# A change to a kernel

A Trainium2 kernel in Tile for eight cores. Each change is traced through the code before it is run; then its result is given, and at the end why.

## The inputs

From the reference program:

~~~python
kernel_name = 'mk_rec_standalone_d1_rec_r8_16dac0'
~~~

The reference program's inputs, by name, type and shape, before any split over the cores:

~~~text
r_keys: bfloat16 [512, 1024, 64]
r_queries: bfloat16 [512, 64]
L0_rec_W_att: bfloat16 [64, 64]
L0_rec_gru_Wx: bfloat16 [64, 192]
L0_rec_gru_Wh: bfloat16 [64, 192]
L0_rec_gru_b_in: bfloat16 [192]
L0_rec_gru_b_rec: bfloat16 [192]
L0_rec_agru_Wx: bfloat16 [64, 128]
L0_rec_agru_Wh: bfloat16 [64, 128]
L0_rec_agru_b: bfloat16 [128]
~~~

## The kernel

This version passes the check below.

~~~python
from concourse import bass, mybir
from concourse.masks import make_identity
from concourse.kernels.custom_comms.mesh import tile_mesh_allgather_device
A = mybir.AluOpType
F = mybir.ActivationFunctionType
BF = mybir.dt.bfloat16
F16 = mybir.dt.float16
F32 = mybir.dt.float32
AX = mybir.AxisListType
T = 1024
L = 76
NCH = 12
NSTEP = 188
GC = 6
SB = 4
TAIL = 28
GN = GC * 32
PAIRS = 32
TOL = 2.0 ** -7
NEVAL = 3
NSAMP = 64
NB = 4
def input_shard_spec():
    s = ("core_a", "core_b", "hbm")
    return {"r_keys": (s, None, None), "r_queries": (s, None)}
def kernel(tc, ins, outs):
    nc = tc.nc
    keys = ins["r_keys"]
    with tc.sbuf_pool(name="const", bufs=1) as cp, tc.sbuf_pool(name="gall", bufs=1) as gp:
        def bd(name, src, ngate, q):
            t = cp.tile([128, ngate, 128], BF, name=name)
            nc.vector.memset(t[:], 0.0)
            v = src[:, :].rearrange("e (g u) -> e g u", g=ngate)
            q.dma_start(out=t[0:64, :, 0:64], in_=v)
            q.dma_start(out=t[64:128, :, 64:128], in_=v)
            return t
        G = gp.tile([128, T, 32], F16, name="G")
        mm = nc.tensor.matmul
        kw = dict(skip_group_check=True)
        ET = mybir.EngineType
        sc_pool = tc.psum_pool(name="scp", bufs=1)
        sc = sc_pool.__enter__().tile([128, T], F32, name="sc")
        with (
            tc.sbuf_pool(name="xp", bufs=1) as xp,
            tc.sbuf_pool(name="stg", bufs=3) as stg,
            tc.sbuf_pool(name="wk", bufs=2) as wk,
            tc.psum_pool(name="psg", bufs=1) as psg,
        ):
            identb = cp.tile([128, 128], BF, name="identb")
            make_identity(nc, identb[:])
            WX = bd("WX", ins["L0_rec_gru_Wx"], 3, nc.scalar)
            WH = bd("WH", ins["L0_rec_gru_Wh"], 3, nc.scalar)
            def bias(name, src, ngate, q):
                t = cp.tile([128, ngate], BF, name=name)
                v = src[:].rearrange("(g u) -> u g", g=ngate)
                with nc.allow_non_contiguous_dma("a few bias values"):
                    for h in range(2):
                        q.dma_start(out=t[h * 64:(h + 1) * 64, :], in_=v)
                return t
            brow = cp.tile([128, 128], BF, name="brow")
            ones = cp.tile([128, GN], BF, name="ones")
            nc.vector.memset(brow[:], 0.0)
            nc.vector.memset(ones[:], 1.0)
            b_h = ins["L0_rec_gru_b_in"][128:192].rearrange("(o h u) -> o h u", o=1, h=1)
            nc.gpsimd.dma_start(out=brow[0:1, :].rearrange("o (h u) -> o h u", h=2), in_=b_h.broadcast_to([1, 2, 64]))
            bin_ = bias("bin", ins["L0_rec_gru_b_in"], 3, nc.scalar)
            brec = bias("brec", ins["L0_rec_gru_b_rec"], 3, nc.gpsimd)
            X = xp.tile([128, T, 32], BF, name="X")
            kmain = keys[:, 0:NCH * L, :].rearrange("(h i) (k s) e -> k h i s e", h=2, k=NCH)
            ktail = keys[:, NCH * L:T, :].rearrange("(h i) (v u) e -> v h i u e", h=2, v=4)
            sts = {}
            runs = [0] + list(range(SB, L, 2 * SB)) + [L]
            run_of = [n for n in range(len(runs) - 1) for _ in range(runs[n], runs[n + 1])]
            def early(st):
                return st[:, 0:SB].rearrange("p s h e -> p (s h e)").rearrange("p (h s e) -> p h s e", h=2, s=SB)
            def load_x(n, queues):
                lo, hi = runs[n], runs[n + 1]
                sts[n] = []
                for kg in range(NCH // 4):
                    st = stg.tile([128, 2 * SB, 2, 64], BF, name=f"st{kg}")
                    if n == 0:
                        for k4 in range(4):
                            queues[(kg * 4 + k4) % len(queues)].dma_start(
                                out=early(st)[k4 * 32:(k4 + 1) * 32], in_=kmain[kg * 4 + k4, :, :, lo:hi].rearrange("h i s e -> i h s e")
                            )
                        sts[n].append(st)
                        continue
                    for k4 in range(4):
                        for h in range(2):
                            queues[(kg * 8 + k4 * 2 + h) % len(queues)].dma_start(out=st[k4 * 32:(k4 + 1) * 32, 0:hi - lo, h, :], in_=kmain[kg * 4 + k4, h, :, lo:hi])
                    sts[n].append(st)
            def load_tail():
                sts["t"] = stg.tile([128, TAIL, 2, 64], BF, name="stt", bufs=1)
                for v in range(4):
                    for h in range(2):
                        nc.sync.dma_start(out=sts["t"][v * 32:(v + 1) * 32, :, h, :], in_=ktail[v, h])
            load_x(0, [nc.sync, nc.gpsimd])
            ident = cp.tile([128, 128], F16, name="ident")
            nc.vector.tensor_copy(out=ident[:], in_=identb[:])
            bzr = cp.tile([128, 2], F32, name="bzr")
            brh = cp.tile([128, 1], F32, name="brh")
            ab = cp.tile([128, 2], F32, name="ab")
            QW = cp.tile([128, PAIRS + 1, 64], F16, name="QW")
            a16 = cp.tile([64, T], F16, name="a16")
            om32 = cp.tile([64, T], F32, name="om32")
            sel = cp.tile([64, NB, 128], F16, name="sel")
            nc.gpsimd.tensor_copy(
                out=sel[:].rearrange("b i (h u) -> b i h u", h=2),
                in_=ident[0:64, 0:64].rearrange("b (h i) -> b i h", h=2)[:, 0:NB, :].unsqueeze(3).broadcast_to([64, NB, 2, 64]),
            )
            nc.vector.memset(QW[:], 0.0)
            warm = cp.tile([128, 1], F32, name="warm")
            nc.vector.memset(warm[:], 0.0)
            nc.scalar.activation(out=warm[:], in_=warm[:], func=F.Sigmoid)
            nc.vector.tensor_tensor(out=bzr[:], in0=bin_[:, 0:2], in1=brec[:, 0:2], op=A.add)
            nc.vector.tensor_copy(out=brh[:], in_=brec[:, 2:3])
            def late_consts():
                pt = sc[:, 384:512]
                nc.vector.tensor_copy(out=ab[:], in_=abias[:])
                mm(pt[0:64, 0:64], lhsT=wq[:, 0:64], rhs=identb[0:64, 0:64], start=True, stop=True)
                mm(pt[0:64, 64:128], lhsT=wq[:, 64:128], rhs=identb[0:64, 0:64], start=True, stop=True)
                yield
                wT = cp.tile([64, 128], BF, name="wT")
                qT = cp.tile([64, 64], BF, name="qT")
                nc.vector.tensor_copy(out=wT[:, 0:64], in_=pt[0:64, 0:64])
                nc.vector.tensor_copy(out=wT[:, 64:128], in_=pt[0:64, 0:64])
                nc.vector.tensor_copy(out=qT[:], in_=pt[0:64, 64:128])
                yield
                mm(pt[:, 0:64], lhsT=wT[:], rhs=qT[:], start=True, stop=True)
                yield
                for h in range(2):
                    dst = QW[h * 64:(h + 1) * 64].rearrange("p i b -> p (i b)")
                    nc.vector.tensor_copy(out=dst[:, h * 32:h * 32 + 65 * 31 + 1:65], in_=pt[h * 64:(h + 1) * 64, h * 32:h * 32 + 32])
                    yield
            def tx(s, kg):
                if s < SB:
                    for h in range(2):
                        mm(sc[h * 64:h * 64 + 64, s % 2 * 512 + kg * 128:s % 2 * 512 + (kg + 1) * 128], lhsT=early(sts[0][kg])[:, h, s, :], rhs=identb[:], start=True, stop=True)
                    return
                if s < L:
                    src = sts[run_of[s]][kg][:, s - runs[run_of[s]]].rearrange("p h e -> p (h e)")
                elif s < L + TAIL and kg == 0:
                    src = sts["t"][:, s - L].rearrange("p h e -> p (h e)")
                else:
                    return
                mm(sc[:, s % 2 * 512 + kg * 128:s % 2 * 512 + (kg + 1) * 128], lhsT=src, rhs=identb[:], start=True, stop=True)
            def xout(s):
                n, t0, step = (NCH, s, L) if s < L else (4, NCH * L + s - L, TAIL)
                nc.scalar.copy(out=X[:, t0:t0 + (n - 1) * step + 1:step, :], in_=sc[:, s % 2 * 512:s % 2 * 512 + n * 32].rearrange("p (k i) -> p k i", i=32))
            def feed(s):
                if s < L and s in runs and run_of[s] + 2 < len(runs) - 1:
                    load_x(run_of[s] + 2, [nc.sync])
                if s == 8:
                    load_tail()
            def cols(t, g, j):
                t0 = L * GC * g + j
                return t[:, t0:t0 + (GC - 1) * L + 1:L, :]
            def v3(t):
                return t[:].rearrange("p (k i) -> p k i", i=32)
            S = {}
            def new(pool, nm, g, j, dt=F16):
                t = pool.tile([128, GN], dt, name=f"{nm}{g}")
                S[nm, g, j] = t
                return t
            for g in range(2):
                nc.vector.memset(new(wk, "p", g, -1)[:], 0.0)
                nc.vector.memset(new(wk, "zg", g, -1)[:], 0.0)
                t = new(wk, "gi", g, -1)
                nc.vector.memset(t[:], 0.0)
                S["g", g, -1] = v3(t)
            def rx(g, j):
                t = new(psg, "pr", g, j, F32)
                mm(v3(t), lhsT=WX[:, 1, :], rhs=cols(X, g, j), start=True, stop=False, **kw)
            def zx(g, j):
                t = new(psg, "pz", g, j, F32)
                mm(v3(t), lhsT=WX[:, 0, :], rhs=cols(X, g, j), start=True, stop=False, **kw)
            def rzg(g, j):
                mm(S["pr", g, j][:], lhsT=WH[:, 1, :], rhs=S["zg", g, j - 1][:], start=False, stop=False, **kw)
            def rp(g, j):
                mm(S["pr", g, j][:], lhsT=WH[:, 1, :], rhs=S["p", g, j - 1][:], start=False, stop=True, **kw)
            def sx(g, j):
                t = S["pb", g, j] = psg.tile([128, 2, 256], F32, name=f"pb{g}")
                mm(t[:, 1, 0:GN], lhsT=brow[:], rhs=ones[:], start=True, stop=False, **kw)
                mm(t[:, 1, 0:GN].rearrange("p (k i) -> p k i", i=32), lhsT=WX[:, 2, :], rhs=cols(X, g, j), start=False, stop=False, **kw)
            def rhg(g, j):
                mm(S["pb", g, j][:, 0, 0:GN].rearrange("p (k i) -> p k i", i=32), lhsT=WH[:, 2, :], rhs=S["g", g, j - 1], start=False, stop=True, **kw)
            def zgm(g, j):
                mm(v3(S["pz", g, j]), lhsT=WH[:, 0, :], rhs=S["g", g, j - 1], start=False, stop=True, **kw)
            def gg(g, j):
                if j == 0:
                    return
                dst = S["g", g, j - 1] = cols(G, g, j - 1)
                if j == NSTEP:
                    dst = v3(S["end"][g])
                nc.vector.tensor_tensor(out=dst, in0=v3(S["zg", g, j - 1]), in1=v3(S["p", g, j - 1]), op=A.add)
            def r(g, j):
                nc.scalar.activation(out=new(wk, "r", g, j)[:], in_=S["pr", g, j][:], func=F.Sigmoid, bias=bzr[:, 1:2])
            def z(g, j):
                nc.scalar.activation(out=new(wk, "z", g, j)[:], in_=S["pz", g, j][:], func=F.Sigmoid, bias=bzr[:, 0:1])
            def m1(g, j):
                nc.vector.scalar_tensor_tensor(out=new(wk, "m", g, j)[:], in0=S["pb", g, j][:, 0, 0:GN], scalar=brh[:], in1=S["r", g, j][:], op0=A.add, op1=A.mult)
            def im(g, j):
                mm(S["pb", g, j][:, 1, 0:GN], lhsT=ident[:], rhs=S["m", g, j][:], start=False, stop=True, **kw)
            def zn(g, j):
                nc.vector.tensor_scalar(out=new(wk, "zn", g, j)[:], in0=S["z", g, j][:], scalar1=-1.0, scalar2=1.0, op0=A.mult, op1=A.add)
            def zg(g, j):
                nc.gpsimd.tensor_tensor(out=v3(new(wk, "zg", g, j)), in0=v3(S["z", g, j]), in1=S["g", g, j - 1], op=A.mult)
            def p(g, j):
                nc.vector.scalar_tensor_tensor(out=new(wk, "p", g, j)[:], in0=S["pb", g, j][:, 1, 0:GN], scalar=0.0, in1=S["zn", g, j][:], op0=A.max, op1=A.mult)
            period = [
                (p, 0, 0), (xout, 0, 0), (im, 1, 1), (zg, 1, 1), (rx, 1, 2), (zn, 1, 1), (rzg, 0, 1), (rp, 0, 1), (gg, 0, 1), (sx, 0, 1),
                (p, 1, 1), (r, 0, 1), (zgm, 0, 1), (rhg, 0, 1), (rzg, 1, 2), (z, 0, 1), (rp, 1, 2), (gg, 1, 2), (zx, 1, 2), (sx, 1, 2),
                (m1, 0, 1), (r, 1, 2), (rhg, 1, 2), (zg, 0, 1), (zgm, 1, 2), (zn, 0, 1), (zx, 0, 2), (im, 0, 1), (m1, 1, 2), (z, 1, 2),
                (tx, 0, 0), (tx, 2, 0), (rx, 0, 2), (tx, 1, 0),
            ]
            PF = 2
            dg = gp.tile([128, NCH - 1, 32], F16, name="dg")
            dd = gp.tile([128, NCH - 1, 32], F32, name="dd")
            S["end"] = [gp.tile([128, GN], F16, name=f"end{g}") for g in range(2)]
            load_x(1, [nc.sync])
            AX_ = bd("AWX", ins["L0_rec_agru_Wx"], 2, nc.sync)
            AH = bd("AWH", ins["L0_rec_agru_Wh"], 2, nc.sync)
            abias = bias("abias", ins["L0_rec_agru_b"], 2, nc.sync)
            wq = cp.tile([64, 128], BF, name="wq")
            nc.sync.dma_start(out=wq[:, 0:64], in_=ins["L0_rec_W_att"][:, :])
            nc.sync.dma_start(out=wq[:, 64:128], in_=ins["r_queries"][:, :])
            late = late_consts()
            pieces = [
                (0, 112, 1, 114), (112, 20, 6, 134), (568, 20, 6, 134), (132, 24, 5, 158), (512, 24, 6, 158), (968, 24, 1, 158),
                (156, 32, 5, NSTEP + 2), (536, 32, 6, NSTEP + 2), (992, 32, 1, NSTEP + 2),
            ]
            todo = [(i,) + pc for pc in pieces for i in range(PAIRS)]
            def logit(m):
                if todo and m >= todo[0][4]:
                    i, t0, n, nk, _ = todo.pop(0)
                    o, v = (sc[:, t0:t0 + n], G[:, t0:t0 + n, i]) if nk == 1 else (
                        sc[:, t0:t0 + nk * L].rearrange("b (k j) -> b k j", j=L)[:, :, 0:n],
                        G[:, t0:t0 + nk * L, i].rearrange("p (k j) -> p k j", j=L)[:, :, 0:n],
                    )
                    mm(o, lhsT=QW[:, i:i + 2, :].rearrange("p i b -> p (i b)"), rhs=v, start=i == 0, stop=i == PAIRS - 1, **kw)
            with tc.manual_schedule(engines={ET.PE, ET.Activation, ET.DVE, ET.Pool}):
                for s in range(PF):
                    feed(s)
                    for kg in range(3):
                        tx(s, kg)
                    if s + 1 < PF:
                        xout(s)
                for m in range(-2, NSTEP + 2):
                    s = m + 2 + PF
                    feed(s)
                    if m >= 24:
                        next(late, None)
                    for op, g, o in period:
                        j = m + o
                        if op is tx:
                            if s < L + TAIL:
                                tx(s, g)
                            logit(m)
                        elif op is xout:
                            if s - 1 < L + TAIL:
                                xout(s - 1)
                        elif 0 <= j < NSTEP or (op is gg and j == NSTEP):
                            op(g, j)
            for g in range(2):
                n = GC - g
                t0 = g * GC * L + NSTEP - 1
                nc.gpsimd.tensor_tensor(
                    out=dg[:, g * GC:g * GC + n, :], in0=v3(S["end"][g])[:, 0:n, :], in1=G[:, t0:t0 + (n - 1) * L + 1:L, :], op=A.subtract
                )
            nc.gpsimd.tensor_tensor(out=dd[:], in0=dg[:], in1=dg[:], op=A.mult)
            for g in range(2):
                nc.vector.tensor_copy(out=cols(G, g, NSTEP - 1), in_=v3(S["end"][g]))
            while todo:
                logit(NSTEP + 2)
        def gs(i, half):
            return G[:, half * 512:(half + 1) * 512, i]
        HT = cp.tile([128, PAIRS], BF, name="HT")
        with tc.tile_pool(name="dr", bufs=1, space=bass.MemoryType.DRAM) as dr:
            aD = dr.tile([2, PAIRS, T], F16, name="aD")
            oD = dr.tile([2, PAIRS, T], F32, name="oD")
            def softmax(lg):
                with tc.sbuf_pool(name="att", bufs=1) as at:
                    mx = at.tile([64, 1], F32, name="mx")
                    sm = at.tile([64, 1], F32, name="sm")
                    rs = at.tile([64, 1], F32, name="rs")
                    ex = at.tile([64, 1024], F32, name="ex")
                    nc.vector.reduce_max(out=mx[:], in_=lg[0:64, :], axis=AX.X)
                    nc.vector.tensor_scalar(out=mx[:], in0=mx[:], scalar1=-1.0, scalar2=None, op0=A.mult)
                    nc.scalar.activation(out=ex[:], in_=lg[0:64, :], func=F.Exp, bias=mx[:], accum_out=sm[:])
                    nc.vector.reciprocal(out=rs[:], in_=sm[:])
                    nc.scalar.activation(out=warm[0:64, :], in_=sm[:], func=F.Sigmoid)
                    nc.vector.tensor_scalar(out=a16[:], in0=ex[:], scalar1=rs[:], scalar2=None, op0=A.mult)
                    nc.sync.dma_start(out=aD[:, :, :].rearrange("h i t -> (h i) t"), in_=a16[:])
                    nc.vector.tensor_scalar(out=om32[:], in0=a16[:], scalar1=-1.0, scalar2=1.0, op0=A.mult, op1=A.add)
                    nc.sync.dma_start(out=oD[:, :, :].rearrange("h i t -> (h i) t"), in_=om32[:])
            softmax(sc)
            sc_pool.__exit__(None, None, None)
            mags = cp.tile([128, 4], F32, name="mags")
            nc.vector.reduce_max(out=mags[:, 0:1], in_=dd[:].rearrange("p k i -> p (k i)"), axis=AX.X)
            ge = cp.tile([128, 2], F32, name="ge")
            for g in range(2):
                nc.vector.reduce_max(out=ge[:, g:g + 1], in_=S["end"][g][:], axis=AX.X, apply_absolute_value=True)
            nc.vector.reduce_max(out=mags[:, 1:2], in_=ge[:], axis=AX.X)
            nc.vector.tensor_tensor(out=mags[:, 1:2], in0=mags[:, 1:2], in1=mags[:, 1:2], op=A.mult)
            acc = cp.tile([128, NSAMP], F32, name="acc")
            def fixed_point(neval):
                nc.vector.memset(acc[:], 0.0)
                with (
                    tc.sbuf_pool(name="ab", bufs=2) as pa_,
                    tc.sbuf_pool(name="kk", bufs=1) as kp,
                    tc.sbuf_pool(name="tmp", bufs=3) as tp,
                    tc.psum_pool(name="aps2", bufs=1) as ps,
                ):
                    K = [[kp.tile([128, T + 1], F16, name=f"k{l}_{n}") for n in range(4)] for l in range(NB)]
                    for l in range(NB):
                        for n in range(4):
                            nc.vector.memset(K[l][n][:, 0:1], 0.0)
                    al, om = {}, {}
                    def load_a(i):
                        al[i] = pa_.tile([128, T], F16, name=f"al{i % NB}")
                        om[i] = pa_.tile([128, T], F32, name=f"om{i % NB}")
                        if i < NB:
                            return
                        for h in range(2):
                            hp = slice(h * 64, h * 64 + 64)
                            nc.sync.dma_start(out=al[i][hp], in_=aD[h, i:i + 1, :].broadcast_to([64, T]))
                            nc.sync.dma_start(out=om[i][hp], in_=oD[h, i:i + 1, :].broadcast_to([64, T]))
                    blocks, per = PAIRS // NB, NB * neval
                    keyed = [(-1.0 + l / NB, l, 0) for l in range(NB)]
                    for blk in range(blocks - 2):
                        for e in range(per):
                            keyed.append((blk * per + e, blk * NB + e % NB, 1 + e // NB))
                        for l in range(NB):
                            keyed.append((blk * per + 2.5 * (l + 1) + 0.25, (blk + 1) * NB + l, 0))
                    seq = [(i, ev) for _, i, ev in sorted(keyed)]
                    a0, b0 = PAIRS - 2 * NB, PAIRS - NB
                    seq += [u for l in range(NB) for u in ((a0 + l, 1), (b0 + l, 0))]
                    for ev in range(1, neval):
                        seq += [u for l in range(NB) for u in ((b0 + l, ev), (a0 + l, ev + 1))]
                    seq += [(b0 + l, neval) for l in range(NB)]
                    U = [{} for _ in seq]
                    halves = [slice(0, 512), slice(512, 1024)]
                    def kbuf(i, ev):
                        return K[i % NB][(i // NB % 2) * 2 + ev % 2]
                    def s_spread(n):
                        t = ps.tile([128, T], F32, name="pC" if n % 2 else "pR")
                        for hs in halves:
                            mm(t[:, hs], lhsT=sel[:, n, :], rhs=a16[:, hs], start=True, stop=True)
                        nc.scalar.copy(out=al[n][:], in_=t[:])
                        nc.scalar.activation(out=om[n][:], in_=t[:], func=F.Copy, scale=-1.0, bias=1.0)
                    def s_load(n):
                        i, ev = seq[n]
                        if ev == 1 and i + NB < PAIRS:
                            load_a(i + NB)
                    def s_R(n):
                        i, ev = seq[n]
                        if ev:
                            t = U[n]["R"] = ps.tile([128, T], F32, name="pR")
                            for half, hs in enumerate(halves):
                                mm(t[:, hs], lhsT=AX_[:, 0, :], rhs=gs(i, half), start=True, stop=False)
                            for hs in halves:
                                mm(t[:, hs], lhsT=AH[:, 0, :], rhs=kbuf(i, ev - 1)[:, hs], start=False, stop=True)
                    def s_C(n):
                        i, ev = seq[n]
                        if ev:
                            t = U[n]["C"] = ps.tile([128, T], F32, name="pC")
                            for hs in halves:
                                mm(t[:, hs], lhsT=AH[:, 1, :], rhs=kbuf(i, ev - 1)[:, hs], start=True, stop=True)
                    def s_rc(n):
                        if seq[n][1]:
                            t = U[n]["rc"] = tp.tile([128, T], F16, name="rc", bufs=2)
                            nc.scalar.copy(out=t[:], in_=U[n]["C"][:])
                    def s_r(n):
                        if seq[n][1]:
                            t = U[n]["r"] = tp.tile([128, T], F16, name="ar", bufs=2)
                            nc.scalar.activation(out=t[:], in_=U[n]["R"][:], func=F.Sigmoid, bias=ab[:, 0:1])
                    def s_m(n):
                        if seq[n][1]:
                            t = U[n]["m"] = tp.tile([128, T], F16, name="am", bufs=2)
                            nc.vector.tensor_tensor(out=t[:], in0=U[n]["rc"][:], in1=U[n]["r"][:], op=A.mult)
                    def s_X(n):
                        i, ev = seq[n]
                        t = U[n]["S"] = ps.tile([128, T], F32, name="pS", bufs=2)
                        for half, hs in enumerate(halves):
                            mm(t[:, hs], lhsT=AX_[:, 1, :], rhs=gs(i, half), start=True, stop=ev == 0)
                        if ev:
                            for hs in halves:
                                mm(t[:, hs], lhsT=ident[:], rhs=U[n]["m"][:, hs], start=False, stop=True)
                    def s_c(n):
                        t = U[n]["c"] = tp.tile([128, T], F16, name="ac")
                        nc.scalar.activation(out=t[:], in_=U[n]["S"][:], func=F.Relu, bias=ab[:, 1:2])
                    def s_p(n):
                        t = U[n]["p"] = tp.tile([128, T], F16, name="apc")
                        nc.gpsimd.tensor_tensor(out=t[:], in0=U[n]["c"][:], in1=al[seq[n][0]][:], op=A.mult)
                    def s_scan(n):
                        i, ev = seq[n]
                        nc.vector.tensor_tensor_scan(
                            out=kbuf(i, ev)[:, 1:T + 1], data0=om[i][:], data1=U[n]["p"][:], initial=0.0, op0=A.mult, op1=A.add
                        )
                        U[n] = {}
                    def s_out(n):
                        i, ev = seq[n]
                        if ev == neval:
                            kn, ko = kbuf(i, ev), kbuf(i, ev - 1)
                            nc.gpsimd.tensor_copy(out=HT[:, i:i + 1], in_=kn[:, T:T + 1])
                            d = tp.tile([128, NSAMP], F16, name="d")
                            sl = slice(T // NSAMP, T + 1, T // NSAMP)
                            nc.gpsimd.tensor_tensor(out=d[:], in0=kn[:, sl], in1=ko[:, sl], op=A.subtract)
                            t = U[n]["dd"] = tp.tile([128, NSAMP], F32, name="dd")
                            nc.gpsimd.tensor_tensor(out=t[:], in0=d[:], in1=d[:], op=A.mult)
                    def s_watch(n):
                        if seq[n][1] == neval:
                            nc.vector.tensor_tensor(out=acc[:], in0=acc[:], in1=U[n]["dd"][:], op=A.max)
                    stages = [
                        (s_load, 0), (s_R, 0), (s_rc, 0), (s_m, 1), (s_scan, 3), (s_C, -1), (s_c, 2), (s_r, 0),
                        (s_X, 1), (s_p, 2), (s_out, 4), (s_watch, 5),
                    ]
                    for l in range(NB):
                        load_a(l)
                    with tc.manual_schedule(engines={ET.PE, ET.Activation, ET.DVE, ET.Pool}):
                        for n in range(-2, NB):
                            if n >= 0:
                                s_spread(n)
                                s_p(n)
                                s_scan(n)
                            if n + 2 < NB:
                                s_X(n + 2)
                                s_c(n + 2)
                        for n in range(NB - 1, len(seq) + 5):
                            for st, lag in stages:
                                if NB <= n - lag < len(seq):
                                    st(n - lag)
            fixed_point(NEVAL)
            flag = cp.tile([1, 1], mybir.dt.int32, name="flag")
            def judge():
                with tc.psum_pool(name="chp", bufs=1) as chp, tc.sbuf_pool(name="chs", bufs=1) as chs:
                    nc.vector.reduce_max(out=mags[:, 2:3], in_=acc[:], axis=AX.X)
                    nc.vector.reduce_max(out=mags[:, 3:4], in_=HT[:], axis=AX.X, apply_absolute_value=True)
                    nc.vector.tensor_tensor(out=mags[:, 3:4], in0=mags[:, 3:4], in1=mags[:, 3:4], op=A.mult)
                    m16 = chs.tile([128, 4], BF, name="m16")
                    nc.vector.tensor_copy(out=m16[:], in_=mags[:])
                    pm = chp.tile([1, 4, 128], F32, name="pm")
                    for q in range(4):
                        mm(pm[:, q, :], lhsT=m16[:, q:q + 1], rhs=identb[:], start=True, stop=True)
                    mg = chs.tile([1, 4], F32, name="mg")
                    nc.vector.reduce_max(out=mg[:], in_=pm[:], axis=AX.X)
                    ok = chs.tile([1, 2], F32, name="ok")
                    nc.vector.scalar_tensor_tensor(out=ok[:], in0=mg[:, 1:4:2], scalar=TOL * TOL, in1=mg[:, 0:3:2], op0=A.mult, op1=A.is_ge)
                    nc.vector.tensor_scalar(out=ok[:], in0=ok[:], scalar1=-1.0, scalar2=1.0, op0=A.mult, op1=A.add)
                    nc.vector.scalar_tensor_tensor(out=flag[:], in0=ok[:, 0:1], scalar=2.0, in1=ok[:, 1:2], op0=A.mult, op1=A.add)
                return nc.values_load(flag[0:1, 0:1], min_val=0, max_val=3)
            with tc.If(judge() >= 1):
                fixed_point(2 * NEVAL)
                with tc.If(judge() >= 1):
                    UF = 8
                    with tc.sbuf_pool(name="fs", bufs=1) as fs, tc.psum_pool(name="fp", bufs=1) as fp:
                        gst = fs.tile([128, 32], F16, name="gst")
                        nc.vector.memset(gst[:], 0.0)
                        with tc.For_i(0, T, UF) as t0:
                            st = fs.tile([64, UF, 64], BF, name="fst")
                            nc.sync.dma_start(out=st[:], in_=keys[:, bass.ds(t0, UF), :])
                            px = fp.tile([128, UF, 32], F32, name="px")
                            for u in range(UF):
                                for h in range(2):
                                    hb = slice(h * 32, h * 32 + 32)
                                    mm(px[h * 64:(h + 1) * 64, u, :], lhsT=st[hb, u, :], rhs=identb[hb, hb], start=True, stop=True)
                            xs = fs.tile([128, UF, 32], BF, name="fx")
                            nc.vector.tensor_copy(out=xs[:], in_=px[:])
                            gb = fs.tile([128, UF, 32], F16, name="gb")
                            for u in range(UF):
                                gp_ = gst[:] if u == 0 else gb[:, u - 1, :]
                                pg = [fp.tile([128, 32], F32, name=f"pg{q}") for q in range(4)]
                                mm(pg[3][:], lhsT=brow[:], rhs=ones[:, 0:32], start=True, stop=False)
                                for q, wx, wh in ((0, 0, 0), (1, 1, 1), (2, None, 2), (3, 2, None)):
                                    if wx is not None:
                                        mm(pg[q][:], lhsT=WX[:, wx, :], rhs=xs[:, u, :], start=q < 2, stop=False)
                                    if wh is not None:
                                        mm(pg[q][:], lhsT=WH[:, wh, :], rhs=gp_, start=wx is None, stop=True)
                                z, r, m, zn, zg, p = [fs.tile([128, 32], F16, name=f"f{nm}") for nm in ("z", "r", "m", "zn", "zg", "p")]
                                nc.scalar.activation(out=z[:], in_=pg[0][:], func=F.Sigmoid, bias=bzr[:, 0:1])
                                nc.scalar.activation(out=r[:], in_=pg[1][:], func=F.Sigmoid, bias=bzr[:, 1:2])
                                nc.vector.scalar_tensor_tensor(out=m[:], in0=pg[2][:], scalar=brh[:], in1=r[:], op0=A.add, op1=A.mult)
                                mm(pg[3][:], lhsT=ident[:], rhs=m[:], start=False, stop=True)
                                nc.vector.tensor_scalar(out=zn[:], in0=z[:], scalar1=-1.0, scalar2=1.0, op0=A.mult, op1=A.add)
                                nc.vector.tensor_tensor(out=zg[:], in0=z[:], in1=gp_, op=A.mult)
                                nc.vector.scalar_tensor_tensor(out=p[:], in0=pg[3][:], scalar=0.0, in1=zn[:], op0=A.max, op1=A.mult)
                                nc.vector.tensor_tensor(out=gb[:, u, :], in0=zg[:], in1=p[:], op=A.add)
                            nc.vector.tensor_copy(out=gst[:], in_=gb[:, UF - 1, :])
                            nc.vector.tensor_copy(out=G[:, bass.ds(t0, UF), :], in_=gb[:])
                    with tc.psum_pool(name="aps", bufs=1) as aps:
                        lg = aps.tile([128, T], F32, name="lg")
                        for half in range(2):
                            for i in range(PAIRS):
                                mm(lg[:, half * 512:(half + 1) * 512], lhsT=QW[:, i:i + 2, :].rearrange("p i b -> p (i b)"), rhs=gs(i, half), start=i == 0, stop=i == PAIRS - 1)
                        softmax(lg)
                    with tc.sbuf_pool(name="fs2", bufs=1) as fs, tc.psum_pool(name="fp2", bufs=1) as fp:
                        hst = fs.tile([128, 32], F16, name="hst")
                        nc.vector.memset(hst[:], 0.0)
                        with tc.For_i(0, T, UF) as t0:
                            a8 = fs.tile([128, 32, UF], F16, name="a8")
                            o8 = fs.tile([128, 32, UF], F32, name="o8")
                            for h in range(2):
                                hp = slice(h * 64, h * 64 + 64)
                                with nc.allow_non_contiguous_dma("a few steps of each row"):
                                    nc.sync.dma_start(out=a8[hp], in_=aD[h:h + 1, :, bass.ds(t0, UF)].broadcast_to([64, 32, UF]))
                                    nc.sync.dma_start(out=o8[hp], in_=oD[h:h + 1, :, bass.ds(t0, UF)].broadcast_to([64, 32, UF]))
                            gb = fs.tile([128, UF, 32], F16, name="gb2")
                            nc.vector.tensor_copy(out=gb[:], in_=G[:, bass.ds(t0, UF), :])
                            for u in range(UF):
                                pr, pc, pq = [fp.tile([128, 32], F32, name=f"h{q}") for q in range(3)]
                                mm(pr[:], lhsT=AX_[:, 0, :], rhs=gb[:, u, :], start=True, stop=False)
                                mm(pr[:], lhsT=AH[:, 0, :], rhs=hst[:], start=False, stop=True)
                                mm(pc[:], lhsT=AH[:, 1, :], rhs=hst[:], start=True, stop=True)
                                mm(pq[:], lhsT=AX_[:, 1, :], rhs=gb[:, u, :], start=True, stop=False)
                                r, m, c, ac, oh = [fs.tile([128, 32], F16, name=f"g{nm}") for nm in ("r", "m", "c", "a", "o")]
                                nc.scalar.activation(out=r[:], in_=pr[:], func=F.Sigmoid, bias=ab[:, 0:1])
                                nc.vector.tensor_tensor(out=m[:], in0=pc[:], in1=r[:], op=A.mult)
                                mm(pq[:], lhsT=ident[:], rhs=m[:], start=False, stop=True)
                                nc.scalar.activation(out=c[:], in_=pq[:], func=F.Relu, bias=ab[:, 1:2])
                                nc.vector.tensor_tensor(out=ac[:], in0=c[:], in1=a8[:, :, u], op=A.mult)
                                nc.vector.tensor_tensor(out=oh[:], in0=hst[:], in1=o8[:, :, u], op=A.mult)
                                nc.vector.tensor_tensor(out=hst[:], in0=oh[:], in1=ac[:], op=A.add)
                        nc.vector.tensor_copy(out=HT[:], in_=hst[:])
        with tc.sbuf_pool(name="op", bufs=1) as op, tc.psum_pool(name="ops", bufs=1) as ops:
            every = op.tile([128, 8, PAIRS], BF, name="every")
            tile_mesh_allgather_device(tc, every[:], HT[:], "R p f -> S p R f", replica_groups=[list(range(8))])
            res = op.tile([128, 2, 128], BF, name="res")
            for R in range(2):
                po = ops.tile([128, 128], BF, name=f"po{R}")
                nc.tensor.transpose(po[:], every[:, R * 4:R * 4 + 4, :], identb[:])
                nc.vector.tensor_copy(out=res[:, R, :], in_=po[:])
                ov = outs[0][:, :].rearrange("(R r h i) u -> R r i h u", R=2, r=4, h=2)
                for r4 in range(4):
                    (nc.sync if r4 % 2 else nc.scalar).dma_start(out=ov[R, r4], in_=res[r4 * 32:(r4 + 1) * 32, R, :].rearrange("p (h u) -> p h u", h=2))
~~~

## The check

Each version is built for the chip and then run in the instruction-level simulator with its race detector on. The run must end, and the outputs must be finite and agree with the reference within bounds. A version can fail by a data race, a semaphore race, a deadlock, NaN or inf, wrong values, a read of memory that it has not written, or a refusal by the build. The simulator fills memory that was never written with NaN and refuses most reads of bytes that still belong to an earlier tile. Tile gives a tile its slot at its first write; tiles of one tag take their slots in the order in which the code first writes them, while other ready work may be reordered; a deadlock over slots is found when the kernel is built.

## Change 1, to the kernel above

~~~diff
--- before.py
+++ after.py
@@ -190,8 +190,6 @@
                 if j == 0:
                     return
                 dst = S["g", g, j - 1] = cols(G, g, j - 1)
-                if j == NSTEP:
-                    dst = v3(S["end"][g])
                 nc.vector.tensor_tensor(out=dst, in0=v3(S["zg", g, j - 1]), in1=v3(S["p", g, j - 1]), op=A.add)
             def r(g, j):
                 nc.scalar.activation(out=new(wk, "r", g, j)[:], in_=S["pr", g, j][:], func=F.Sigmoid, bias=bzr[:, 1:2])
@@ -216,7 +214,10 @@
             PF = 2
             dg = gp.tile([128, NCH - 1, 32], F16, name="dg")
             dd = gp.tile([128, NCH - 1, 32], F32, name="dd")
-            S["end"] = [gp.tile([128, GN], F16, name=f"end{g}") for g in range(2)]
+            met = gp.tile([128, NCH - 1, 32], F16, name="met")
+            def joint(g):
+                n, t0 = GC - g, g * GC * L + NSTEP - 1
+                return slice(g * GC, g * GC + n), G[:, t0:t0 + (n - 1) * L + 1:L, :]
             load_x(1, [nc.sync])
             AX_ = bd("AWX", ins["L0_rec_agru_Wx"], 2, nc.sync)
             AH = bd("AWH", ins["L0_rec_agru_Wh"], 2, nc.sync)
@@ -250,6 +251,9 @@
                     feed(s)
                     if m >= 24:
                         next(late, None)
+                    if m in (120, 124):
+                        ks_, v = joint((m - 120) // 4)
+                        nc.gpsimd.tensor_copy(out=met[:, ks_, :], in_=v)
                     for op, g, o in period:
                         j = m + o
                         if op is tx:
@@ -262,14 +266,9 @@
                         elif 0 <= j < NSTEP or (op is gg and j == NSTEP):
                             op(g, j)
             for g in range(2):
-                n = GC - g
-                t0 = g * GC * L + NSTEP - 1
-                nc.gpsimd.tensor_tensor(
-                    out=dg[:, g * GC:g * GC + n, :], in0=v3(S["end"][g])[:, 0:n, :], in1=G[:, t0:t0 + (n - 1) * L + 1:L, :], op=A.subtract
-                )
+                ks_, v = joint(g)
+                nc.gpsimd.tensor_tensor(out=dg[:, ks_, :], in0=v, in1=met[:, ks_, :], op=A.subtract)
             nc.gpsimd.tensor_tensor(out=dd[:], in0=dg[:], in1=dg[:], op=A.mult)
-            for g in range(2):
-                nc.vector.tensor_copy(out=cols(G, g, NSTEP - 1), in_=v3(S["end"][g]))
             while todo:
                 logit(NSTEP + 2)
         def gs(i, half):
@@ -297,12 +296,9 @@
             sc_pool.__exit__(None, None, None)
             mags = cp.tile([128, 4], F32, name="mags")
             nc.vector.reduce_max(out=mags[:, 0:1], in_=dd[:].rearrange("p k i -> p (k i)"), axis=AX.X)
-            ge = cp.tile([128, 2], F32, name="ge")
-            for g in range(2):
-                nc.vector.reduce_max(out=ge[:, g:g + 1], in_=S["end"][g][:], axis=AX.X, apply_absolute_value=True)
-            nc.vector.reduce_max(out=mags[:, 1:2], in_=ge[:], axis=AX.X)
+            nc.vector.reduce_max(out=mags[:, 1:2], in_=met[:].rearrange("p k i -> p (k i)"), axis=AX.X, apply_absolute_value=True)
             nc.vector.tensor_tensor(out=mags[:, 1:2], in0=mags[:, 1:2], in1=mags[:, 1:2], op=A.mult)
-            acc = cp.tile([128, NSAMP], F32, name="acc")
+            acc = cp.tile([128, NB, NSAMP], F16, name="acc")
             def fixed_point(neval):
                 nc.vector.memset(acc[:], 0.0)
                 with (
@@ -338,7 +334,7 @@
                     for ev in range(1, neval):
                         seq += [u for l in range(NB) for u in ((b0 + l, ev), (a0 + l, ev + 1))]
                     seq += [(b0 + l, neval) for l in range(NB)]
-                    U = [{} for _ in seq]
+                    U, far = [{} for _ in seq], {}
                     halves = [slice(0, 512), slice(512, 1024)]
                     def kbuf(i, ev):
                         return K[i % NB][(i // NB % 2) * 2 + ev % 2]
@@ -406,11 +402,12 @@
                             d = tp.tile([128, NSAMP], F16, name="d")
                             sl = slice(T // NSAMP, T + 1, T // NSAMP)
                             nc.gpsimd.tensor_tensor(out=d[:], in0=kn[:, sl], in1=ko[:, sl], op=A.subtract)
-                            t = U[n]["dd"] = tp.tile([128, NSAMP], F32, name="dd")
-                            nc.gpsimd.tensor_tensor(out=t[:], in0=d[:], in1=d[:], op=A.mult)
+                            if i % NB == 0:
+                                far["t"] = tp.tile([128, NB, NSAMP], F16, name="dd", bufs=2)
+                            nc.gpsimd.tensor_tensor(out=far["t"][:, i % NB, :], in0=d[:], in1=d[:], op=A.mult)
                     def s_watch(n):
-                        if seq[n][1] == neval:
-                            nc.vector.tensor_tensor(out=acc[:], in0=acc[:], in1=U[n]["dd"][:], op=A.max)
+                        if seq[n][1] == neval and seq[n][0] % NB == NB - 1:
+                            nc.vector.tensor_tensor(out=acc[:], in0=acc[:], in1=far["t"][:], op=A.max)
                     stages = [
                         (s_load, 0), (s_R, 0), (s_rc, 0), (s_m, 1), (s_scan, 3), (s_C, -1), (s_c, 2), (s_r, 0),
                         (s_X, 1), (s_p, 2), (s_out, 4), (s_watch, 5),
@@ -434,7 +431,7 @@
             flag = cp.tile([1, 1], mybir.dt.int32, name="flag")
             def judge():
                 with tc.psum_pool(name="chp", bufs=1) as chp, tc.sbuf_pool(name="chs", bufs=1) as chs:
-                    nc.vector.reduce_max(out=mags[:, 2:3], in_=acc[:], axis=AX.X)
+                    nc.vector.reduce_max(out=mags[:, 2:3], in_=acc[:].rearrange("p l t -> p (l t)"), axis=AX.X)
                     nc.vector.reduce_max(out=mags[:, 3:4], in_=HT[:], axis=AX.X, apply_absolute_value=True)
                     nc.vector.tensor_tensor(out=mags[:, 3:4], in0=mags[:, 3:4], in1=mags[:, 3:4], op=A.mult)
                     m16 = chs.tile([128, 4], BF, name="m16")
~~~

### Trace

1. The hunks in order.
 - `gg`: at j == NSTEP it now writes `cols(G, g, 187)` instead of `S["end"][g]`.
 - New tile `met` [128, 11, 32] F16 in `gp`, and helper `joint(g)`; the `end0`/`end1` tiles go.
 - Inside the manual schedule, a Pool `tensor_copy` of a G slice into `met` at m = 120 and m = 124.
 - After the loop, `dg` = G slice minus `met`; the two copies from `end` into G go.
 - `mags[:, 1:2]` comes from `met`; `ge` goes; `acc` becomes [128, 4, 64] F16.
 - `far` dictionary; tag `dd` becomes [128, 4, 64] F16 with bufs=2, one tile per block of four pairs; `s_watch` fires only for the last pair of a block and reads all of `far["t"]`.
 - `judge` flattens `acc` before its reduction.

2. `met` indices. `joint(0)`: n = 6, t0 = 187, positions 187, 263, ..., 567, slice 0:6. `joint(1)`: n = 5, t0 = 643, positions 643 to 947, slice 6:11. Both stay in T = 1024 and fill all 11 rows of `met`. m = 120 gives argument 0, and m = 124 gives (4)//4 = 1.

3. Does G at m = 120 hold the value the old code compared with? Position k·76 + 187 equals chunk k+1 at step 111 and chunk k+2 at step 35. The later of these is step 111, written by `gg` with j = 112: at m = 111 for group 0 (offset 1) and m = 110 for group 1 (offset 2). Position 567 belongs to chunk 6, group 1, step 111 (456 + 111); position 947 is chunk 11, step 111 (836 + 111). By m = 120 all are written, and nothing writes them again before j = 188. The old `dg` read the same step-111 values after the loop, so the subtraction has the same operands.

4. Does the direct write to G at j = 188 disturb a reader? For step 111 of the next chunk the readers were `zgm`, `rhg` and `zg`, near m = 112. The logit pieces due at 114, 134 and 158 cover offsets 0–111, 112–131 and 132–155 modulo the strides; the offset 187 + 76k lies only in the pieces starting at 156, 536 and 992, due at 190. The loop ends at m = 189, so those run in `while todo`, after the write. Among the chunks, position 1023 is written only by chunk 11 step 187, through `cols(G, 1, 187)` = 643 + 5·76 = 1023. The `met` copy precedes the overwrite in program order, and Tile tracks the write-after-read on G.

5. Legality. The added Pool copies are SBUF to SBUF, F16, with partitions in dim 0; GpSimd does not touch PSUM here. Each core reads its own partitions, so the Trainium skill's GPSIMD warning about cross-core partitions does not arise. The reduction of `met` gives F32 `mags`. `S["end"]` has no remaining user. `acc` and the `dd` operands are all [128, 4, 64] F16. Space changes by under a kilobyte.

6. The magnitude in `mags[:, 1:2]` now covers 11 joints instead of 12 chunk ends; the values are of one kind, so the guard changes only slightly. F16 squares can lose small values, which affects only the flag, not the outputs directly.

7. `dd` tiles in the first blocks. Is `far["t"]` the right tile when `s_watch` reads it? The sequence `keyed` for block 0 with neval = 3 and per = 12: ev 3 has keys 8, 9, 10, 11 for l = 0..3, with the next block's ev 0 of l = 3 at 10.25. The units are (0,3), (1,3), (2,3), (7,0), (3,3). `s_out` of (0,3) allocates the tile, and the later three fill rows 1, 2, 3. `s_watch` for (3,3) runs one tick after its `s_out`. On that tick `s_out` handles the following unit, which is block 1's (4,1) or an ev-0 unit by its key, not an ev-3 unit, so `far["t"]` still names block 0's tile. All four rows are written.

8. A middle block, blk = 3: ev-3 keys are 44..47 and the next ev-3 key is 56. The same separation holds. Slots alternate between two buffers, each freed after its `s_watch`.

9. The tail. Here a0 = 24 and b0 = 28. For ev = 2 the code emits `((b0 + l, ev), (a0 + l, ev + 1))`: (28,2), (24,3), (29,2), (25,3), (30,2), (26,3), (31,2), (27,3). Then `seq += [(b0 + l, neval) for l in range(NB)]` appends (28,3), (29,3), (30,3), (31,3). So (27,3), the last of block 6, is immediately followed by (28,3), the first of block 7. Call their indices q and q+1.

10. The tick n = q + 5. `stages` lists `(s_out, 4), (s_watch, 5)` in that order. `s_out(q + 1)` runs first: i = 28, i % 4 == 0, so `far["t"] = tp.tile(...)` replaces block 6's tile, and row 0 of the new tile is written. Then `s_watch(q)`: seq[q] = (27, 3), 27 % 4 == 3, so it executes `in1=far["t"][:]`, which now names block 7's tile. Rows 1, 2 and 3 of that tile are written only by `s_out(q+2)`, `(q+3)` and `(q+4)`, on later ticks. The old code kept the tile in `U[n]["dd"]`, bound to the unit; the new name is shared.

11. What do those bytes hold? Tag `dd` has bufs=2. Blocks 0..7 take slots 0,1,0,1,0,1,0,1, so block 7 lands in the slot of block 5, whose `s_watch` is long done. Row 0 was just written by the new tile; the other 3 × 64 F16 values per partition still belong to block 5's tile. The DVE read covers all of them. Does a dependency order it after the later writes? No: those writes come later in the traced code and become write-after-read dependents of this read, so the read cannot see them.

12. Could it deadlock instead? Block 7's first write waits only for block 5's release, which has happened; block 6's tile has its four writers and no reader. The Pool and DVE orders have no cycle. Could a race be met instead? Tile orders the read after row 0's write and before rows 1–3, so accesses are ordered.

13. Weighing. The G and `met` rewrite closes: line `if m in (120, 124)` comes after the step-111 writes. The `dd` sharing fails on every schedule: at the block 6 to block 7 border `s_watch` reads a tile of which three quarters is unwritten and still an earlier tile's data. The numbers themselves would probably leave the output unchanged, but the simulator refuses such a read. The forecast is a refused stale read in `fixed_point(3)`, near its end.

Verdict before the run: it reads memory that it has not written, or goes out of bounds (chance of passing: 4 in 100).

### Result

The version read memory that it had not written, or went out of bounds.

~~~text
concourse.bass_interp.WorkerFailure: Worker process crashed during simulation: 1 (exit code 1), 2 (exit code 1), 3 (exit code 1), 4 (exit code 1), 5 (exit code 1), 6 (exit code 1), 7 (exit code 1), 8 (exit code 1)
Worker 1 raised RuntimeError: Attempt to read data for sbuf tensor dd_13490 (id: 2991) accessed memory that's potentially conflicting with
- dd_12814 (line 406, id: 2842)
(The other workers' errors are in this exception's `raised`, and on stderr.)
~~~

## Trying a fix

Steps 10 and 11 hold: `dd_13490` is likely block 7's tile, read whole by `s_watch` of pair 27, and `dd_12814` block 5's, whose bytes remain in rows 1 to 3. A repair can bind each `dd` tile to its own block of four pairs.

~~~diff
--- before.py
+++ after.py
@@ -404,9 +404,9 @@
                             nc.gpsimd.tensor_tensor(out=d[:], in0=kn[:, sl], in1=ko[:, sl], op=A.subtract)
                             if i % NB == 0:
-                                far["t"] = tp.tile([128, NB, NSAMP], F16, name="dd", bufs=2)
-                            nc.gpsimd.tensor_tensor(out=far["t"][:, i % NB, :], in0=d[:], in1=d[:], op=A.mult)
+                                far[i // NB] = tp.tile([128, NB, NSAMP], F16, name="dd", bufs=2)
+                            nc.gpsimd.tensor_tensor(out=far[i // NB][:, i % NB, :], in0=d[:], in1=d[:], op=A.mult)
                     def s_watch(n):
                         if seq[n][1] == neval and seq[n][0] % NB == NB - 1:
-                            nc.vector.tensor_tensor(out=acc[:], in0=acc[:], in1=far["t"][:], op=A.max)
+                            nc.vector.tensor_tensor(out=acc[:], in0=acc[:], in1=far[seq[n][0] // NB][:], op=A.max)
                     stages = [
                         (s_load, 0), (s_R, 0), (s_rc, 0), (s_m, 1), (s_scan, 3), (s_C, -1), (s_c, 2), (s_r, 0),
~~~

Pair 27 now reads the tile of block 6, whose four rows are written. At the border blocks 6 and 7 are both live, which two buffers allow, since block 5's last read came long before. No space is added. The remaining risk is the hidden part: the direct write into G, the early `met` copies and the F16 guard, all of which hold when traced through the code. Chance of passing: 91 in 100.

The patched version passed the check.

The run confirms that keying the `dd` tile by block ends the refused read, and that two buffers suffice where blocks 6 and 7 overlap. The patch cures the fault and gives up nothing of the change: one tile per block and one comparison per four pairs remain. The direct write into G, the `met` copies and the F16 guard passed together with it, so none is proven alone. The patched version was not run on a chip.

## Why change 1 failed

The check's own rule decides: it refuses most reads of bytes that still belong to an earlier tile, this DVE read among them. Before the change, `U[n]["dd"]` bound each tile to its unit, so the order of the stages did not matter.

On a chip nothing would stop: block 5's values are already in `acc`, but block 6's differences would never reach it, so the guard would silently skip four pairs; the outputs suffer only where those pairs needed the fallback (not run).

The trace in hindsight. Step 10 decided it, on the tail order listed in step 9. Recounted, the keys 8 to 11 with (7,0) at 10.25, the ev-3 keys 44 to 47, the slots 0,1,0,1,0,1,0,1, and positions 187, 567, 643, 947 and 1023 all hold. Step 6 rests on a guess: that taking `mags[:, 1:2]` from `met` changes the guard "only slightly" is not shown by the code. The pass of the patched version settles, in the simulator only, that the `met` copies, the direct write into G and the F16 `acc` are not refused.

To carry over. When a software-pipelined stage hands a tile to a later stage through one shared variable, check the tightest spacing of consecutive producers, the tail of the schedule included, against the lag and the order of the stages.
